# A change to a kernel

A Trainium2 kernel in raw Bass. Each change is traced through the code before it is run; then its result is given, and at the end why.

## The inputs

From the reference program:

~~~python
kernel_name = 'mk_adaln_ffn_d1_seqx_r4_e3015e'
_drawn_inputs = setup_inputs
def setup_inputs(seed: int=0):
    np.random.seed(seed)
    _w = jnp.asarray
    def _rec_inputs():
        import jax
        import jax.numpy as jnp
        _rk = jax.random.key(seed)
        x = -7.109e-05 + 0.9999 * jax.random.normal(jax.random.fold_in(_rk, 1), (64, 64, 1024), jnp.float32)
        _lenS = 64 - jax.random.randint(jax.random.fold_in(_rk, 7), (64,), 0, max(1, 64 // 4) + 1, jnp.int32)
        _lenS2 = 64 - jax.random.randint(jax.random.fold_in(_rk, 8), (64,), 0, max(1, 64 // 4) + 1, jnp.int32)
        itok_B_0_15 = jax.random.randint(jax.random.fold_in(_rk, 11), (64,), 0, 16, jnp.int32)
        return (x, itok_B_0_15)
    x, itok_B_0_15 = _rec_inputs()
    def _L0_cond_setup():
        import jax, jax.numpy as jnp
        import numpy as np
        NUM_CONDITIONS = 16
        IN_CH = 64
        OUT_CH = 64
        B = 64
        T = 1024
        key = jax.random.key(seed)
        k_x, k_w, k_c = jax.random.split(key, 3)
        x = jax.random.normal(k_x, (B, IN_CH, T), dtype=jnp.float32)
        bound = float(np.sqrt(6.0 / IN_CH))
        weights = jax.random.uniform(k_w, (NUM_CONDITIONS, IN_CH, OUT_CH), dtype=jnp.float32, minval=-bound, maxval=bound)
        condition = jax.random.randint(k_c, (B,), 0, NUM_CONDITIONS, dtype=jnp.int64)
        return {'x': x, 'weights': weights, 'condition': condition}
    _L0_cond_all = _L0_cond_setup()
    _L0_cond_in = {k: v for k, v in _L0_cond_all.items() if k in ('weights',)}
    del _L0_cond_all
    def _L0_ffn_setup():
        import jax, jax.numpy as jnp
        import numpy as np
        B, S, D_IN, D_OUT = (2, 512, 1024, 1024)
        E, K, R = (8, 2, 16)
        SCALING = 32.0 / 16.0
        key = jax.random.key(seed)
        ks = jax.random.split(key, 6)
        x = jax.random.normal(ks[0], (B, S, D_IN), dtype=jnp.float32)
        gate_w = jax.random.normal(ks[1], (E, D_IN), dtype=jnp.float32) * 0.02
        base_w = jax.random.normal(ks[2], (D_OUT, D_IN), dtype=jnp.float32) * 0.02
        base_b = jax.random.normal(ks[3], (D_OUT,), dtype=jnp.float32) * 0.02
        lora_A = jax.random.normal(ks[4], (E, R, D_IN), dtype=jnp.float32) * 0.02
        lora_B = jax.random.normal(ks[5], (E, D_OUT, R), dtype=jnp.float32) * 0.02
        return {'x': x, 'gate_w': gate_w, 'base_w': base_w, 'base_b': base_b, 'lora_A': lora_A, 'lora_B': lora_B}
    _L0_ffn_all = _L0_ffn_setup()
    _L0_ffn_in = {k: v for k, v in _L0_ffn_all.items() if k in ('gate_w', 'base_w', 'base_b', 'lora_A', 'lora_B')}
    del _L0_ffn_all
    return {'x': x, 'itok_B_0_15': itok_B_0_15, 'L0_cond_weights': _L0_cond_in['weights'], 'L0_ffn_gate_w': _L0_ffn_in['gate_w'], 'L0_ffn_base_w': _L0_ffn_in['base_w'], 'L0_ffn_base_b': _L0_ffn_in['base_b'], 'L0_ffn_lora_A': _L0_ffn_in['lora_A'], 'L0_ffn_lora_B': _L0_ffn_in['lora_B']}
def setup_inputs(seed=0):
    import zlib
    import numpy as np
    out = dict(_drawn_inputs(seed))
    spreads = {}
    factors = {'L0_ffn_base_b': 4.057}
    for name, (base, spread) in spreads.items():
        noise = np.random.default_rng([zlib.crc32(name.encode()), seed]).standard_normal(out[name].shape)
        drawn = base * np.exp(spread * noise) if base else spread * noise
        out[name] = jnp.asarray(drawn.astype(out[name].dtype))
    for name, factor in factors.items():
        out[name] = (out[name] * factor).astype(out[name].dtype)
    return out
~~~

## The kernel

This version passes the check below.

~~~python
from contextlib import ExitStack
import concourse.bass as bass
from concourse import mybir
ALU = mybir.AluOpType
ACT = mybir.ActivationFunctionType
F32 = mybir.dt.float32
F32R = mybir.dt.float32r
I32 = mybir.dt.int32
U32 = mybir.dt.uint32
AX_X = mybir.AxisListType.X
P = 128
TOP_K = 2
SCALING = 32.0 / 16.0
def adaln_ffn_kernel(
    nc: bass.Bass,
    x: bass.AP,
    condition: bass.AP,
    cond_w: bass.AP,
    proj_w: bass.AP,
    lora_b: bass.AP,
    base_b: bass.AP,
    out: bass.AP,
):
    B, CH, T = x.shape
    O = out.shape[2]
    ER = lora_b.shape[0]
    N = proj_w.shape[1]
    NE = N - O - ER
    RANK = ER // NE
    KT = T // P
    CONDITIONS = cond_w.shape[1] // CH
    PAIRS = B * CH // P
    HALF_K = KT // 2
    assert 2 * CH == P and ER == P and KT % 2 == 0 and PAIRS % 2 == 0 and O % 8 == 0
    BW = (N + 2) // 3 + (N + 2) // 3 % 2
    BANKS = [(0, BW), (BW, 2 * BW), (2 * BW, N)]
    TAIL = O - 2 * BW
    RANKS = (TAIL, TAIL + ER)
    GATES = (TAIL + ER, TAIL + ER + NE)
    STAGES = 4
    x_pairs = x.rearrange("(n two) c t -> n (two c) t", two=2)
    out_pairs = out.rearrange("(n two) c o -> n (two c) o", two=2)
    with ExitStack() as ctx:
        def sb(name, shape, dt):
            return ctx.enter_context(nc.sbuf_tensor(name, shape, dt))
        def sem(name):
            return ctx.enter_context(nc.semaphore(name))
        w_raw = sb("w_raw", [P, STAGES, N], F32)
        w_hi = sb("w_hi", [P, KT, N], F32R)
        w_lo = sb("w_lo", [P, KT, N], F32R)
        lb_raw = sb("lb_raw", [P, O], F32)
        lb_hi = sb("lb_hi", [P, O], F32R)
        lb_lo = sb("lb_lo", [P, O], F32R)
        bias = sb("bias", [P, O], F32)
        cw = sb("cw", [P, cond_w.shape[1]], F32)
        cond_sb = sb("cond_sb", [1, B], I32)
        ident = sb("ident", [P, P], F32)
        earlier = sb("earlier", [P, NE, NE], F32)
        x_sb = sb("x_sb", [P, 2, T], F32)
        w_pair = sb("w_pair", [P, 2, P], F32)
        y_hi = sb("y_hi", [P, 2, KT, P], F32R)
        y_lo = sb("y_lo", [P, 2, KT, P], F32R)
        res = sb("res", [P, 2, O], F32)
        logits_sb = sb("logits_sb", [P, NE], F32)
        top = sb("top", [P, 1], F32)
        below = sb("below", [P, NE], F32)
        exps = sb("exps", [P, NE], F32)
        greater = sb("greater", [P, NE, NE], F32)
        ties = sb("ties", [P, NE, NE], F32)
        rank = sb("rank", [P, NE], F32)
        chosen = sb("chosen", [P, NE], F32)
        sum_exps = sb("sum_exps", [P, 1], F32)
        scale = sb("scale", [P, 1], F32)
        gate = sb("gate", [P, NE], F32)
        low = sb("low", [P, ER], F32)
        lowT_hi = sb("lowT_hi", [P, P], F32R)
        lowT_lo = sb("lowT_lo", [P, P], F32R)
        acc = ctx.enter_context(nc.psum_tensor("acc", [P, 2, 3, 512], F32))
        mixed = ctx.enter_context(nc.psum_tensor("mixed", [P, 2, 512], F32))
        cond_in = sem("cond_in")
        cw_in = sem("cw_in")
        w_in = [sem(f"w_in{i}") for i in range(STAGES)]
        lb_in = sem("lb_in")
        bias_in = sem("bias_in")
        w_hi_ready = sem("w_hi_ready")
        w_ready = sem("w_ready")
        lb_hi_ready = sem("lb_hi_ready")
        lb_ready = sem("lb_ready")
        w_pair_zero = sem("w_pair_zero")
        ident_zero = sem("ident_zero")
        consts_ready = sem("consts_ready")
        x_in = [sem("x_in0"), sem("x_in1")]
        stored = [sem("stored0"), sem("stored1")]
        sel_ready = sem("sel_ready")
        mix_done = sem("mix_done")
        y_hi_ready = sem("y_hi_ready")
        y_ready = sem("y_ready")
        proj_done = sem("proj_done")
        logits_ready = sem("logits_ready")
        top_ready = sem("top_ready")
        below_ready = sem("below_ready")
        exp_ready = sem("exp_ready")
        compared = sem("compared")
        ties_ready = sem("ties_ready")
        ahead_ready = sem("ahead_ready")
        rank_ready = sem("rank_ready")
        chosen_ready = sem("chosen_ready")
        sum_exps_ready = sem("sum_exps_ready")
        scale_ready = sem("scale_ready")
        gate_ready = sem("gate_ready")
        low_ready = sem("low_ready")
        lowT_done = sem("lowT_done")
        lowT_hi_ready = sem("lowT_hi_ready")
        lowT_ready = sem("lowT_ready")
        lora_done = sem("lora_done")
        sum_ready = sem("sum_ready")
        res_ready = sem("res_ready")
        block = ctx.enter_context(nc.Block())
        LOOPS = (PAIRS - 4) // 2
        @block.sync
        def _(sp):
            sp.dma_start(cond_sb[:, :], condition).then_inc(cond_in, 16)
            for half in range(2):
                sp.dma_start(cw[half * CH:(half + 1) * CH, :], cond_w).then_inc(cw_in, 16)
            def load_x(j, c):
                sp.dma_start(x_sb[:, c % 2, :], x_pairs[2 * j + c]).then_inc(x_in[c % 2], 16)
            load_x(0, 0)
            for k in range(KT):
                if k >= STAGES:
                    sp.wait_ge(w_hi_ready, k - STAGES + 1)
                    sp.wait_ge(w_ready, k - STAGES + 1)
                sp.dma_start(w_raw[:, k % STAGES, :], proj_w[k * P:(k + 1) * P, :]).then_inc(w_in[k % STAGES], 16)
                if k == 0:
                    load_x(0, 1)
            sp.dma_start(bias[:, :], base_b.partition_broadcast(P)).then_inc(bias_in, 16)
            sp.dma_start(lb_raw[:, :], lora_b).then_inc(lb_in, 16)
            def step(j, c, first=False, last=False):
                s = 2 * j + c
                if not last:
                    mixed_halves = 2 * s + 2 if type(j) is int else sp.snap(2 * s + 2)
                    sp.wait_ge(sum_ready, s + 1)
                    sp.wait_ge(mix_done, mixed_halves)
                    load_x(j, c + 2)
                if not first:
                    store(j, c - 1)
            def store(j, c):
                sp.wait_ge(res_ready, 2 * j + c + 1)
                sp.dma_start(out_pairs[2 * j + c], res[:, c % 2, :]).then_inc(stored[c % 2], 16)
            step(0, 0, first=True)
            step(0, 1)
            with sp.Fori(0, LOOPS) as j:
                for u in (2, 3):
                    step(j, u)
            for s in (PAIRS - 2, PAIRS - 1):
                step(0, s, last=True)
            store(0, PAIRS - 1)
            for i in range(2):
                sp.wait_ge(stored[i], 16 * (PAIRS // 2))
        @block.gpsimd
        def _(pool):
            nc.gpsimd.memset(w_pair[:, :, :], 0.0).then_inc(w_pair_zero, 1)
            nc.gpsimd.memset(ident[:, :], 0.0).then_inc(ident_zero, 1)
            nc.gpsimd.memset(earlier[:, :, :], 0.0).then_inc(ident_zero, 1)
            pool.wait_ge(ident_zero, 2)
            for e in range(1, NE):
                nc.gpsimd.memset(earlier[:, e, 0:e], 1.0).then_inc(consts_ready, 1)
            nc.gpsimd.affine_select(out=ident[:, :], in_=ident[:, :], compare_op=ALU.not_equal, fill=1.0, base=0,
                                    pattern=[[-1, P]], channel_multiplier=1).then_inc(consts_ready, 1)
            def select(j, c):
                if c >= 2:
                    pool.wait_ge(mix_done, 2 * (2 * j + c) - 2)
                pool.wait_ge(sum_ready, 2 * j + c - 1) if c >= 2 else pool.wait_ge(consts_ready, NE)
                for b in range(2):
                    if b == 1 or c == 1:
                        pool.wait_ge(sel_ready, 2 * (2 * j + c) + b)
                    half = slice(b * CH, (b + 1) * CH)
                    cond = pool.value_load(cond_sb[0:1, bass.ds(4 * j + 2 * c + b, 1)], min_val=0,
                                           max_val=CONDITIONS - 1)
                    nc.gpsimd.tensor_copy(w_pair[half, c % 2, half], cw[half, bass.ds(cond * CH, CH)]) \
                        .then_inc(sel_ready, 1)
            def add_bias(j, c):
                if c >= 2:
                    pool.wait_ge(stored[c % 2], 16 * (j + c // 2))
                pool.wait_ge(x_in[c % 2], 16 * (j + c // 2 + 1))
                pool.wait_ge(sel_ready, 2 * min(PAIRS, 2 * j + c + 2) if type(j) is int else 2 * (2 * j + c + 2))
                nc.gpsimd.tensor_tensor(res[:, c % 2, :], x_sb[:, c % 2, :], bias[:, :], ALU.add).then_inc(sum_ready, 1)
            pool.wait_ge(cond_in, 16)
            pool.wait_ge(cw_in, 32)
            pool.wait_ge(w_pair_zero, 1)
            select(0, 0)
            select(0, 1)
            pool.wait_ge(bias_in, 16)
            add_bias(0, 0)
            select(0, 2)
            add_bias(0, 1)
            select(0, 3)
            with pool.Fori(0, LOOPS) as j:
                for u in (2, 3):
                    add_bias(j, u)
                    select(j, u + 2)
            add_bias(0, PAIRS - 2)
            add_bias(0, PAIRS - 1)
        @block.scalar
        def _(act):
            def y_high(j, c):
                if c >= 2:
                    act.wait_ge(proj_done, 2 * j + c - 1)
                for h in range(2):
                    act.wait_ge(mix_done, 2 * (2 * j + c) + h + 1)
                    nc.scalar.copy(y_hi[:, c % 2, h * HALF_K:(h + 1) * HALF_K, :],
                                   mixed[:, h, :].rearrange("p (k m) -> p k m", m=P)).then_inc(y_hi_ready, 1)
            def gate_exp(j, c):
                act.wait_ge(below_ready, 2 * j + c + 1)
                nc.scalar.activation(exps[:, :], below[:, :], ACT.Exp).then_inc(exp_ready, 1)
            def lowT_high(j, c):
                act.wait_ge(lowT_done, 2 * j + c + 1)
                if c >= 1:
                    act.wait_ge(lora_done, 2 * j + c)
                nc.scalar.copy(lowT_hi[:, :], mixed[:, 0, 0:P]).then_inc(lowT_hi_ready, 1)
            y_high(0, 0)
            for k in range(KT):
                act.wait_ge(w_in[k % STAGES], 16 * (k // STAGES + 1))
                nc.scalar.copy(w_hi[:, k, :], w_raw[:, k % STAGES, :]).then_inc(w_hi_ready, 1)
            act.wait_ge(lb_in, 16)
            nc.scalar.copy(lb_hi[:, :], lb_raw[:, :]).then_inc(lb_hi_ready, 1)
            def step(j, c, first=False, last=False):
                if not first:
                    gate_exp(j, c - 1)
                    lowT_high(j, c - 1)
                if not last:
                    y_high(j, c + 1)
            step(0, 0, first=True)
            step(0, 1)
            with act.Fori(0, LOOPS) as j:
                for u in (2, 3):
                    step(j, u)
            step(0, PAIRS - 2)
            step(0, PAIRS - 1, last=True)
            gate_exp(0, PAIRS - 1)
            lowT_high(0, PAIRS - 1)
        @block.vector
        def _(dve):
            def y_low(j, c):
                for h in range(2):
                    dve.wait_ge(y_hi_ready, 2 * (2 * j + c) + h + 1)
                    ks = slice(h * HALF_K, (h + 1) * HALF_K)
                    nc.vector.tensor_tensor(y_lo[:, c % 2, ks, :], mixed[:, h, :].rearrange("p (k m) -> p k m", m=P),
                                            y_hi[:, c % 2, ks, :].bitcast(F32), ALU.subtract).then_inc(y_ready, 1)
            def gating(j, c):
                n = 2 * j + c + 1
                logits = logits_sb[:, :]
                here = logits.unsqueeze(2).broadcast_to([P, NE, NE])
                other = logits.unsqueeze(1).broadcast_to([P, NE, NE])
                dve.wait_ge(proj_done, n)
                nc.vector.tensor_copy(logits_sb[:, :], acc[:, c % 2, 2, GATES[0]:GATES[1]]).then_inc(logits_ready, 1)
                dve.wait_ge(logits_ready, n)
                nc.vector.reduce_max(top[:, :], logits, AX_X).then_inc(top_ready, 1)
                nc.vector.tensor_tensor(ties[:, :, :], other, here, ALU.is_equal).then_inc(compared, 1)
                dve.wait_ge(top_ready, n)
                nc.vector.tensor_scalar(below[:, :], logits, top[:, :], None, ALU.subtract).then_inc(below_ready, 1)
                nc.vector.tensor_tensor(greater[:, :, :], other, here, ALU.is_gt).then_inc(compared, 1)
                dve.wait_ge(compared, 2 * n)
                nc.vector.tensor_tensor(ties[:, :, :], ties[:, :, :], earlier[:, :, :], ALU.mult) \
                    .then_inc(ties_ready, 1)
                dve.wait_ge(ties_ready, n)
                nc.vector.tensor_tensor(greater[:, :, :], greater[:, :, :], ties[:, :, :], ALU.add) \
                    .then_inc(ahead_ready, 1)
                dve.wait_ge(ahead_ready, n)
                nc.vector.reduce_sum(rank[:, :], greater[:, :, :], AX_X).then_inc(rank_ready, 1)
                dve.wait_ge(rank_ready, n)
                dve.wait_ge(exp_ready, n)
                nc.vector.scalar_tensor_tensor(out=chosen[:, :], in0=rank[:, :], scalar=float(TOP_K), in1=exps[:, :],
                                               op0=ALU.is_lt, op1=ALU.mult).then_inc(chosen_ready, 1)
                dve.wait_ge(chosen_ready, n)
                nc.vector.reduce_sum(sum_exps[:, :], chosen[:, :], AX_X).then_inc(sum_exps_ready, 1)
                dve.wait_ge(sum_exps_ready, n)
                nc.vector.reciprocal(scale[:, :], sum_exps[:, :]).then_inc(scale_ready, 1)
                dve.wait_ge(scale_ready, n)
                nc.vector.tensor_scalar(gate[:, :], chosen[:, :], scale[:, :], SCALING, ALU.mult, ALU.mult) \
                    .then_inc(gate_ready, 1)
                dve.wait_ge(gate_ready, n)
                if c >= 1:
                    dve.wait_ge(lowT_done, n - 1)
                nc.vector.tensor_tensor(low[:, :].rearrange("p (e r) -> p e r", r=RANK),
                                        acc[:, c % 2, 2, RANKS[0]:RANKS[1]].rearrange("p (e r) -> p e r", r=RANK),
                                        gate[:, :].unsqueeze(2).broadcast_to([P, NE, RANK]), ALU.mult) \
                    .then_inc(low_ready, 1)
            def lowT_low(j, c):
                n = 2 * j + c + 1
                dve.wait_ge(lowT_hi_ready, n)
                nc.vector.tensor_tensor(lowT_lo[:, :], mixed[:, 0, 0:P], lowT_hi[:, :].bitcast(F32), ALU.subtract) \
                    .then_inc(lowT_ready, 1)
            def finish(j, c):
                n = 2 * j + c + 1
                dve.wait_ge(lora_done, n)
                dve.wait_ge(sum_ready, n)
                wide = res[:, c % 2, 0:2 * BW].rearrange("p (b m) -> p b m", b=2)
                nc.vector.tensor_tensor(wide, acc[:, c % 2, 0:2, 0:BW], wide, ALU.add)
                tail = res[:, c % 2, 2 * BW:O]
                nc.vector.tensor_tensor(tail, acc[:, c % 2, 2, 0:TAIL], tail, ALU.add).then_inc(res_ready, 1)
            y_low(0, 0)
            for k in range(KT):
                dve.wait_ge(w_hi_ready, k + 1)
                nc.vector.tensor_tensor(w_lo[:, k, :], w_raw[:, k % STAGES, :], w_hi[:, k, :].bitcast(F32),
                                        ALU.subtract).then_inc(w_ready, 1)
            dve.wait_ge(lb_hi_ready, 1)
            nc.vector.tensor_tensor(lb_lo[:, :], lb_raw[:, :], lb_hi[:, :].bitcast(F32), ALU.subtract) \
                .then_inc(lb_ready, 1)
            dve.wait_ge(consts_ready, NE)
            def step(j, c, first=False, last=False):
                if not first:
                    gating(j, c - 1)
                    lowT_low(j, c - 1)
                if not last:
                    y_low(j, c + 1)
                if not first:
                    finish(j, c - 1)
            step(0, 0, first=True)
            step(0, 1)
            with dve.Fori(0, LOOPS) as j:
                for u in (2, 3):
                    step(j, u)
            step(0, PAIRS - 2)
            step(0, PAIRS - 1, last=True)
            gating(0, PAIRS - 1)
            lowT_low(0, PAIRS - 1)
            finish(0, PAIRS - 1)
        @block.tensor
        def _(pe):
            def project(c, k):
                for part, stationary in ((0, y_hi), (1, y_lo)):
                    for b, (lo, hi) in enumerate(BANKS):
                        for moving in (w_hi, w_lo)[:2 - part]:
                            last = nc.tensor.matmul(acc[:, c % 2, b, 0:hi - lo], stationary[:, c % 2, k, :],
                                                    moving[:, k, lo:hi],
                                                    start=(k == 0 and part == 0 and moving is w_hi),
                                                    stop=(k == KT - 1 and part == 1))
                return last
            def mix(j, c, h):
                pair = 2 * j + c
                if h == 0:
                    pe.wait_ge(x_in[c % 2], 16 * (j + c // 2 + 1))
                    pe.wait_ge(sel_ready, 2 * pair + 2)
                for k in range(HALF_K):
                    t = (h * HALF_K + k) * P
                    last = nc.tensor.matmul(mixed[:, h, k * P:(k + 1) * P], x_sb[:, c % 2, t:t + P],
                                            w_pair[:, c % 2, :], start=True, stop=True)
                last.then_inc(mix_done, 1)
            def transpose_low(j, c):
                pe.wait_ge(low_ready, 2 * j + c + 1)
                nc.tensor.transpose(mixed[:, 0, 0:P], low[:, :], ident[:, :]).then_inc(lowT_done, 1)
            def experts(j, c):
                pe.wait_ge(lowT_ready, 2 * j + c + 1)
                for part, stationary in ((0, lowT_hi), (1, lowT_lo)):
                    for b, (lo, hi) in enumerate(BANKS):
                        hi = min(hi, O)
                        for moving in (lb_hi, lb_lo)[:2 - part]:
                            last = nc.tensor.matmul(acc[:, c % 2, b, 0:hi - lo], stationary[:, :], moving[:, lo:hi],
                                                    start=False, stop=(part == 1), skip_group_check=True)
                last.then_inc(lora_done, 1)
            def step(j, c, first=False, last=False):
                s = 2 * j + c
                if c >= 2:
                    pe.wait_ge(res_ready, s - 1)
                for k in range(KT):
                    if k % HALF_K == 0:
                        pe.wait_ge(y_ready, 2 * s + k // HALF_K + 1)
                    if first:
                        pe.wait_ge(w_ready, k + 1)
                    done = project(c, k)
                    if k == KT - 1:
                        done.then_inc(proj_done, 1)
                    if k == 2 and not first:
                        transpose_low(j, c - 1)
                    if k == 3 and not last:
                        if not first:
                            pe.wait_ge(lowT_ready, s)
                        mix(j, c + 1, 0)
                    if k == 4 and not last:
                        mix(j, c + 1, 1)
                    if k == 5 and not first:
                        experts(j, c - 1)
            pe.wait_ge(consts_ready, NE)
            mix(0, 0, 0)
            mix(0, 0, 1)
            step(0, 0, first=True)
            pe.wait_ge(lb_ready, 1)
            step(0, 1)
            with pe.Fori(0, LOOPS) as j:
                for u in (2, 3):
                    step(j, u)
            step(0, PAIRS - 2)
            step(0, PAIRS - 1, last=True)
            transpose_low(0, PAIRS - 1)
            experts(0, PAIRS - 1)
def kernel(**inputs):
    import numpy as np
    import concourse.bacc as bacc
    from concourse.bass_utils import run_bass_kernel_spmd
    x = np.ascontiguousarray(inputs["x"])
    lora_a = np.asarray(inputs["L0_ffn_lora_A"])
    E, R, T = lora_a.shape
    base_w = np.asarray(inputs["L0_ffn_base_w"])
    cond_w = np.asarray(inputs["L0_cond_weights"])
    arrays = {
        "x": x,
        "condition": np.ascontiguousarray(inputs["itok_B_0_15"]).reshape(1, -1),
        "cond_w": np.ascontiguousarray(cond_w.transpose(1, 0, 2)).reshape(cond_w.shape[1], -1),
        "proj_w": np.ascontiguousarray(np.concatenate(
            [base_w, lora_a.reshape(E * R, T), np.asarray(inputs["L0_ffn_gate_w"])]).T),
        "lora_b": np.ascontiguousarray(np.asarray(inputs["L0_ffn_lora_B"]).transpose(0, 2, 1)).reshape(E * R, -1),
        "base_b": np.ascontiguousarray(inputs["L0_ffn_base_b"]),
    }
    nc = bacc.Bacc("TRN2", target_bir_lowering=False, num_devices=1)
    args = [nc.dram_tensor(f"in_{name}", a.shape, mybir.dt.from_np(a.dtype), kind="ExternalInput").ap()
            for name, a in arrays.items()]
    shape = (x.shape[0], x.shape[1], base_w.shape[0])
    out = nc.dram_tensor("out", shape, mybir.dt.float32, kind="ExternalOutput").ap()
    adaln_ffn_kernel(nc, *args, out)
    r = run_bass_kernel_spmd(nc, [{f"in_{name}": a for name, a in arrays.items()}], core_ids=[0])
    return r.results[0]["out"]
~~~

## The check

Each version is built for the chip and then run in the instruction-level simulator with its race detector on. The run must end, and the outputs must be finite and agree with the reference within bounds. A version can fail by a data race, a semaphore race, a deadlock, NaN or inf, wrong values, a read of memory that it has not written, or a refusal by the build. The simulator fills memory that was never written with NaN and refuses most reads of bytes that still belong to an earlier tile.

## Change 1, to the kernel above

~~~diff
--- before.py
+++ after.py
@@ -30,8 +30,7 @@
     KT = T // P
     CONDITIONS = cond_w.shape[1] // CH
     PAIRS = B * CH // P
-    HALF_K = KT // 2
-    assert 2 * CH == P and ER == P and KT % 2 == 0 and PAIRS % 2 == 0 and O % 8 == 0
+    assert 2 * CH == P and ER == P and KT * CH <= 512 and PAIRS % 2 == 0 and O % 8 == 0
     BW = (N + 2) // 3 + (N + 2) // 3 % 2
     BANKS = [(0, BW), (BW, 2 * BW), (2 * BW, N)]
     TAIL = O - 2 * BW
@@ -57,7 +56,7 @@
         ident = sb("ident", [P, P], F32)
         earlier = sb("earlier", [P, NE, NE], F32)
         x_sb = sb("x_sb", [P, 2, T], F32)
-        w_pair = sb("w_pair", [P, 2, P], F32)
+        w_sel = sb("w_sel", [P, 2, CH], F32)
         y_hi = sb("y_hi", [P, 2, KT, P], F32R)
         y_lo = sb("y_lo", [P, 2, KT, P], F32R)
         res = sb("res", [P, 2, O], F32)
@@ -86,7 +85,6 @@
         w_ready = sem("w_ready")
         lb_hi_ready = sem("lb_hi_ready")
         lb_ready = sem("lb_ready")
-        w_pair_zero = sem("w_pair_zero")
         ident_zero = sem("ident_zero")
         consts_ready = sem("consts_ready")
         x_in = [sem("x_in0"), sem("x_in1")]
@@ -137,9 +135,8 @@
             def step(j, c, first=False, last=False):
                 s = 2 * j + c
                 if not last:
-                    mixed_halves = 2 * s + 2 if type(j) is int else sp.snap(2 * s + 2)
                     sp.wait_ge(sum_ready, s + 1)
-                    sp.wait_ge(mix_done, mixed_halves)
+                    sp.wait_ge(mix_done, s + 1)
                     load_x(j, c + 2)
                 if not first:
                     store(j, c - 1)
@@ -158,7 +155,6 @@
                 sp.wait_ge(stored[i], 16 * (PAIRS // 2))
         @block.gpsimd
         def _(pool):
-            nc.gpsimd.memset(w_pair[:, :, :], 0.0).then_inc(w_pair_zero, 1)
             nc.gpsimd.memset(ident[:, :], 0.0).then_inc(ident_zero, 1)
             nc.gpsimd.memset(earlier[:, :, :], 0.0).then_inc(ident_zero, 1)
             pool.wait_ge(ident_zero, 2)
@@ -168,7 +164,7 @@
                                     pattern=[[-1, P]], channel_multiplier=1).then_inc(consts_ready, 1)
             def select(j, c):
                 if c >= 2:
-                    pool.wait_ge(mix_done, 2 * (2 * j + c) - 2)
+                    pool.wait_ge(mix_done, 2 * j + c - 1)
                 pool.wait_ge(sum_ready, 2 * j + c - 1) if c >= 2 else pool.wait_ge(consts_ready, NE)
                 for b in range(2):
                     if b == 1 or c == 1:
@@ -176,7 +172,7 @@
                     half = slice(b * CH, (b + 1) * CH)
                     cond = pool.value_load(cond_sb[0:1, bass.ds(4 * j + 2 * c + b, 1)], min_val=0,
                                            max_val=CONDITIONS - 1)
-                    nc.gpsimd.tensor_copy(w_pair[half, c % 2, half], cw[half, bass.ds(cond * CH, CH)]) \
+                    nc.gpsimd.tensor_copy(w_sel[half, c % 2, :], cw[half, bass.ds(cond * CH, CH)]) \
                         .then_inc(sel_ready, 1)
             def add_bias(j, c):
                 if c >= 2:
@@ -186,7 +182,6 @@
                 nc.gpsimd.tensor_tensor(res[:, c % 2, :], x_sb[:, c % 2, :], bias[:, :], ALU.add).then_inc(sum_ready, 1)
             pool.wait_ge(cond_in, 16)
             pool.wait_ge(cw_in, 32)
-            pool.wait_ge(w_pair_zero, 1)
             select(0, 0)
             select(0, 1)
             pool.wait_ge(bias_in, 16)
@@ -205,10 +200,10 @@
             def y_high(j, c):
                 if c >= 2:
                     act.wait_ge(proj_done, 2 * j + c - 1)
-                for h in range(2):
-                    act.wait_ge(mix_done, 2 * (2 * j + c) + h + 1)
-                    nc.scalar.copy(y_hi[:, c % 2, h * HALF_K:(h + 1) * HALF_K, :],
-                                   mixed[:, h, :].rearrange("p (k m) -> p k m", m=P)).then_inc(y_hi_ready, 1)
+                act.wait_ge(mix_done, 2 * j + c + 1)
+                for b in range(2):
+                    nc.scalar.copy(y_hi[:, c % 2, :, b * CH:(b + 1) * CH],
+                                   mixed[:, b, :].rearrange("p (k m) -> p k m", m=CH)).then_inc(y_hi_ready, 1)
             def gate_exp(j, c):
                 act.wait_ge(below_ready, 2 * j + c + 1)
                 nc.scalar.activation(exps[:, :], below[:, :], ACT.Exp).then_inc(exp_ready, 1)
@@ -241,11 +236,11 @@
         @block.vector
         def _(dve):
             def y_low(j, c):
-                for h in range(2):
-                    dve.wait_ge(y_hi_ready, 2 * (2 * j + c) + h + 1)
-                    ks = slice(h * HALF_K, (h + 1) * HALF_K)
-                    nc.vector.tensor_tensor(y_lo[:, c % 2, ks, :], mixed[:, h, :].rearrange("p (k m) -> p k m", m=P),
-                                            y_hi[:, c % 2, ks, :].bitcast(F32), ALU.subtract).then_inc(y_ready, 1)
+                for b in range(2):
+                    dve.wait_ge(y_hi_ready, 2 * (2 * j + c) + b + 1)
+                    ms = slice(b * CH, (b + 1) * CH)
+                    nc.vector.tensor_tensor(y_lo[:, c % 2, :, ms], mixed[:, b, :].rearrange("p (k m) -> p k m", m=CH),
+                                            y_hi[:, c % 2, :, ms].bitcast(F32), ALU.subtract).then_inc(y_ready, 1)
             def gating(j, c):
                 n = 2 * j + c + 1
                 logits = logits_sb[:, :]
@@ -336,15 +331,15 @@
                                                     start=(k == 0 and part == 0 and moving is w_hi),
                                                     stop=(k == KT - 1 and part == 1))
                 return last
-            def mix(j, c, h):
+            def mix(j, c):
                 pair = 2 * j + c
-                if h == 0:
-                    pe.wait_ge(x_in[c % 2], 16 * (j + c // 2 + 1))
-                    pe.wait_ge(sel_ready, 2 * pair + 2)
-                for k in range(HALF_K):
-                    t = (h * HALF_K + k) * P
-                    last = nc.tensor.matmul(mixed[:, h, k * P:(k + 1) * P], x_sb[:, c % 2, t:t + P],
-                                            w_pair[:, c % 2, :], start=True, stop=True)
+                pe.wait_ge(x_in[c % 2], 16 * (j + c // 2 + 1))
+                pe.wait_ge(sel_ready, 2 * pair + 2)
+                for k in range(KT):
+                    for b in range(2):
+                        rows = slice(b * CH, (b + 1) * CH)
+                        last = nc.tensor.matmul(mixed[:, b, k * CH:(k + 1) * CH], x_sb[rows, c % 2, k * P:(k + 1) * P],
+                                                w_sel[rows, c % 2, :], start=True, stop=True)
                 last.then_inc(mix_done, 1)
             def transpose_low(j, c):
                 pe.wait_ge(low_ready, 2 * j + c + 1)
@@ -362,9 +357,8 @@
                 s = 2 * j + c
                 if c >= 2:
                     pe.wait_ge(res_ready, s - 1)
+                pe.wait_ge(y_ready, 2 * s + 2)
                 for k in range(KT):
-                    if k % HALF_K == 0:
-                        pe.wait_ge(y_ready, 2 * s + k // HALF_K + 1)
                     if first:
                         pe.wait_ge(w_ready, k + 1)
                     done = project(c, k)
@@ -375,14 +369,11 @@
                     if k == 3 and not last:
                         if not first:
                             pe.wait_ge(lowT_ready, s)
-                        mix(j, c + 1, 0)
-                    if k == 4 and not last:
-                        mix(j, c + 1, 1)
+                        mix(j, c + 1)
                     if k == 5 and not first:
                         experts(j, c - 1)
             pe.wait_ge(consts_ready, NE)
-            mix(0, 0, 0)
-            mix(0, 0, 1)
+            mix(0, 0)
             step(0, 0, first=True)
             pe.wait_ge(lb_ready, 1)
             step(0, 1)
~~~

### Trace

1. The hunks in order.
   - Constants: `HALF_K` goes and the assert becomes `KT * CH <= 512`.
   - SBUF: `w_pair [P, 2, P]` becomes `w_sel [P, 2, CH]`.
   - Semaphores: `w_pair_zero` is dropped.
   - sync: `mix_done` threshold `2 * s + 2` becomes `s + 1`; the snap goes.
   - gpsimd: the `w_pair` memset and its wait go; `select` waits `mix_done` at `2 * j + c - 1` and copies into `w_sel[half, c % 2, :]`.
   - scalar: `y_high` waits once, then copies per batch `b` from bank `mixed[:, b, :]` into 64-column slices of `y_hi`.
   - vector: `y_low` does the same into `y_lo`.
   - tensor: `mix` becomes one call of 16 matmuls on 64 partitions each; `y_ready` is waited in full at the start of `step`; one `mix` at `k == 3`.

2. Shapes. T = 1024 gives KT = 8, CH = 64, PAIRS = 32, LOOPS = 14, and KT * CH = 512, so the assert holds. No remaining line of the kernel names `HALF_K`, `w_pair` or `w_pair_zero`: `project`, `experts` and `step` use KT or literals. SBUF shrinks.

3. Are the matmuls the same arithmetic? The old moving operand was block diagonal over two batches. The old output column m of block k was batch m // 64, channel m % 64. Now `x_sb[rows, c % 2, k * P:(k + 1) * P]` is 64 x 128 and `w_sel[rows, c % 2, :]` is 64 x 64, giving 128 x 64 in `mixed[:, b, k * CH:(k + 1) * CH]`. The reader views bank b as (k m) with m = 64 and puts it at `y_hi[:, c % 2, :, b * CH:(b + 1) * CH]`. For b = 1, k = 7: bank columns 448 to 511 go to y_hi block 7, columns 64 to 127. This is the old layout, without the zero products.

4. Is a 64-row operand starting at partition 64 legal, and can the two row tiles collide? The Trainium skill's TensorE page takes the row position from where the operands start and lists 0/32/64/96. Both operands start at 64 for b = 1, and the output starts at partition 0. Its PSUM page warns that different row tiles must not write one bank at the same time. Here b selects the bank: each `mixed[:, b, :]` is 512 fp32, 2 KiB, and `acc` takes six more, eight in all. Row tile 0 writes only bank b = 0 and row tile 64 only b = 1 within `mix`, so the hazard does not arise there.

5. The transpose is the other writer of mixed bank 0, with all 128 rows. In step s it runs at `k == 2`; `mix(j, c + 1)` at `k == 3` follows `pe.wait_ge(lowT_ready, s)`, an increment from DVE after it read that bank, itself after ACT's `lowT_hi_ready`. In the reverse direction, step s + 1 begins with `y_ready` at 2s + 4, so that mix has completed and been read by both engines before the next transpose. The last `transpose_low(0, 31)` follows `experts(0, 30)`, which waited `lowT_ready` 31. Closed.

6. Do `start=True` matmuls in a shared bank damage each other? Each clears the bank's bits and overwrites its own 64 columns, and no mixed column accumulates across these instructions, so the cleared bits cost no data.

7. Could mix overwrite bank 1 before its old reader finishes? Formerly bank 1 was written at `k == 4`, after the second `y_ready` wait. Now the wait `2 * s + 2` stands before k = 0. At s = 0: 2, both halves of pair 0. At s = 16: 34. At s = 30: 62, then mix of pair 31. All reads of pair s are complete by then.

8. ACT against DVE. ACT copies bank 0, increments to 2n + 1, then copies bank 1. DVE with b = 0 waits for 2n + 1 and reads bank 0 while ACT is on bank 1: distinct banks. In SBUF, ACT writes columns 64 to 127 of each k block while DVE reads 0 to 63 of each. These interleave in address range, with block pitch 128, but share no byte. DVE b = 1 waits 2n + 2. PE then waits `y_ready` 2n + 2, so it sees both y_hi and y_lo, which are now produced column half by column half.

9. Slot reuse of y_hi and y_lo: pair n waits `proj_done` at n - 1, meaning pair n - 2 is projected, before ACT's first copy; DVE's y_lo write follows ACT's increment. Good for n = 2 (value 1) through n = 31 (value 30).

10. `mix_done` now counts one per pair, on the final matmul; matmuls complete in program order per the Trainium skill. ACT for pair n waits n + 1. SP reloading x slot s % 2 waits s + 1: s = 0 waits 1, s = 29 waits 30. Pool `select` of pair n waits n - 1: n = 2 waits 1, mix of pair 0 complete; n = 31 waits 30. Every threshold matches the new count, and no user keeps the doubled one. The loop expressions have the same form as those given to `sum_ready` on the same engines. All increments come from PE alone.

11. Who writes w_sel before the first read? `select` with b = 0 and b = 1 covers partitions 0 to 63 and 64 to 127, all 64 columns, and mix waits `sel_ready` at 2 * pair + 2: 2 for pair 0, 64 for pair 31. No zeros are needed. With the memset gone, `select(0, 0)` still waits `cond_in`, `cw_in` and `consts_ready`; source and target partitions agree.

12. Could the earlier full `y_ready` wait close a cycle? Step s + 1 needs y_low(s + 1), which needs DVE gating(s - 1) and lowT_low(s - 1), then ACT y_high(s + 1), then mix(s + 1). Mix was issued in step s at k = 3, after the transpose at k = 2. gating(s - 1) needs `proj_done` s, from step s - 1. `res_ready` s for step s + 1 comes from finish(s - 1), after experts(s - 1) at k = 5 of step s. Nothing there needs step s + 1. At startup, mix(0, 0) precedes step 0, and ACT and DVE both begin with pair 0. Pool's select(0, 2) waits `mix_done` 1 only. No cycle.

13. Remaining operand rules: DVE reads one PSUM tensor and one SBUF tensor; the `bitcast(F32)` of a strided view keeps element size; F32R is still written by ACT and DVE.

14. Weighing: no fault was found. The riskiest new access is the pair of row-tile matmuls into PSUM, closed by `mixed[:, b, k * CH:(k + 1) * CH]`, which gives each row tile its own bank; next is the interleaved y_hi halves, byte-disjoint. The forecast is a pass.

Verdict before the run: it passes the check (chance of passing: 87 in 100).

### Result

The version passed the check.

## Why change 1 passed

A near version failed with a data race:

~~~text
PsumBankConflict: PSUM bank conflict (core 0): Activation READ(mixed) and the earlier PE WRITE(mixed) both use PSUM bank 6, partitions 0-31, and nothing orders them: the earlier instruction is PE instruction #9 and engine Activation is only synchronized with PE instructions through #8.
Prior Instruction I-854 :  PE Matmult out=[dt.float32@mixed_set+256:[[1024, 128], [1, 64]]] in=[dt.float32@w_pair_set:[[256, 64], [1, 64]], dt.float32@x_sb_set+512:[[2048, 64], [1, 128]]] start_tensor_calc=True stop_tensor_calc=True tile_size=(64, 128) tile_position=(0, 0) 
[cut]
~~~

From that version to this one (the hunks that bear on the fault; 8 others are left out):

~~~diff
--- before.py
+++ after.py
@@ -206,8 +201,8 @@
                 if c >= 2:
                     act.wait_ge(proj_done, 2 * j + c - 1)
-                for h in range(2):
-                    act.wait_ge(mix_done, 2 * (2 * j + c) + h + 1)
-                    nc.scalar.copy(y_hi[:, c % 2, h * HALF_K:(h + 1) * HALF_K, :],
-                                   mixed[:, h, :].rearrange("p (k m) -> p k m", m=P)).then_inc(y_hi_ready, 1)
+                act.wait_ge(mix_done, 2 * j + c + 1)
+                for b in range(2):
+                    nc.scalar.copy(y_hi[:, c % 2, :, b * CH:(b + 1) * CH],
+                                   mixed[:, b, :].rearrange("p (k m) -> p k m", m=CH)).then_inc(y_hi_ready, 1)
             def gate_exp(j, c):
                 act.wait_ge(below_ready, 2 * j + c + 1)
@@ -242,9 +237,9 @@
         def _(dve):
             def y_low(j, c):
-                for h in range(2):
-                    dve.wait_ge(y_hi_ready, 2 * (2 * j + c) + h + 1)
-                    ks = slice(h * HALF_K, (h + 1) * HALF_K)
-                    nc.vector.tensor_tensor(y_lo[:, c % 2, ks, :], mixed[:, h, :].rearrange("p (k m) -> p k m", m=P),
-                                            y_hi[:, c % 2, ks, :].bitcast(F32), ALU.subtract).then_inc(y_ready, 1)
+                for b in range(2):
+                    dve.wait_ge(y_hi_ready, 2 * (2 * j + c) + b + 1)
+                    ms = slice(b * CH, (b + 1) * CH)
+                    nc.vector.tensor_tensor(y_lo[:, c % 2, :, ms], mixed[:, b, :].rearrange("p (k m) -> p k m", m=CH),
+                                            y_hi[:, c % 2, :, ms].bitcast(F32), ALU.subtract).then_inc(y_ready, 1)
             def gating(j, c):
                 n = 2 * j + c + 1
@@ -337,15 +332,13 @@
                                                     stop=(k == KT - 1 and part == 1))
                 return last
-            def mix(j, c, h):
+            def mix(j, c):
                 pair = 2 * j + c
-                if h == 0:
-                    pe.wait_ge(x_in[c % 2], 16 * (j + c // 2 + 1))
-                    pe.wait_ge(sel_ready, 2 * pair + 2)
-                for k in range(HALF_K):
-                    t = (h * HALF_K + k) * P
+                pe.wait_ge(x_in[c % 2], 16 * (j + c // 2 + 1))
+                pe.wait_ge(sel_ready, 2 * pair + 2)
+                for k in range(KT):
                     for b in range(2):
-                        half = slice(b * CH, (b + 1) * CH)
-                        last = nc.tensor.matmul(mixed[:, b, h*256+k * CH:h*256+(k + 1) * CH], x_sb[half, c % 2, t:t + P],
-                                            w_pair[half, c % 2, half], start=True, stop=True)
+                        rows = slice(b * CH, (b + 1) * CH)
+                        last = nc.tensor.matmul(mixed[:, b, k * CH:(k + 1) * CH], x_sb[rows, c % 2, k * P:(k + 1) * P],
+                                                w_sel[rows, c % 2, :], start=True, stop=True)
                 last.then_inc(mix_done, 1)
             def transpose_low(j, c):
@@ -365,7 +358,6 @@
                 if c >= 2:
                     pe.wait_ge(res_ready, s - 1)
+                pe.wait_ge(y_ready, 2 * s + 2)
                 for k in range(KT):
-                    if k % HALF_K == 0:
-                        pe.wait_ge(y_ready, 2 * s + k // HALF_K + 1)
                     if first:
                         pe.wait_ge(w_ready, k + 1)
@@ -378,12 +370,9 @@
                         if not first:
                             pe.wait_ge(lowT_ready, s)
-                        mix(j, c + 1, 0)
-                    if k == 4 and not last:
-                        mix(j, c + 1, 1)
+                        mix(j, c + 1)
                     if k == 5 and not first:
                         experts(j, c - 1)
             pe.wait_ge(consts_ready, NE)
-            mix(0, 0, 0)
-            mix(0, 0, 1)
+            mix(0, 0)
             step(0, 0, first=True)
             pe.wait_ge(lb_ready, 1)
~~~

Each `mix` matmul now contracts 64 partitions and writes 64 columns, and one call fills both `mixed` banks. The easiest break was letting ScalarE read a bank before all of its writers had finished.

The near version shows that break. Its `mix` was still called twice per pair, and each call wrote both banks at `h*256+k * CH`. Its ScalarE still waited `2 * (2 * j + c) + h + 1` and then copied the whole bank `mixed[:, h, :]`. The first call issues 4 × 2 = 8 matmuls, and its increment releases the read of bank 0. The message names PE instruction #9, at `mixed_set+256`: the second call's first write (h = 1, k = 0, b = 0), again in bank 0. ScalarE was synchronized only through #8. The rule, stated by the message and by the Trainium skill's PSUM page, is that two engines' accesses to one bank and quadrant need an order.

Here one call issues all 16 matmuls and increments on the last. `act.wait_ge(mix_done, 2 * j + c + 1)` stands before both copies. VectorE follows through `y_hi_ready`, and `pe.wait_ge(y_ready, 2 * s + 2)` keeps the next pair's mix behind both readers.

The layout agrees too: bank b holds batch b and is read with `m=CH` into columns `b * CH:(b + 1) * CH`.

The trace in hindsight. The forecast was right. Steps 7, 8 and 10 decided it: the single count per pair, the full-bank reads behind it, and the `y_ready` wait before the banks are rewritten. Step 4 gave each row tile its own bank.

Step 12 is false where it says "Pool's select(0,2) waits `mix_done` 1 only". That call also waits `sum_ready` at 1, and `sel_ready` at 5 before its second half. The `sum_ready` increment comes from `add_bias(0, 0)`, issued earlier on the same queue, so no cycle follows. Step 10 is false where it says that the loop expressions have the form of those given to `sum_ready` on the same engines: ScalarE never waits `sum_ready`, and its `2 * j + c + 1` has the form of its own `below_ready` wait. The thresholds in that step are still right.

The result settles the simulator's view of the startup order, the layout and the thresholds. It does not show how the chip runs the two row tiles; for that the argument rests on the skill's bank rule.

To carry over. When a matmul split makes each producer call write into several PSUM banks, check that the reader's semaphore count covers the last write to every bank it reads, and that each row tile keeps a bank of its own or has a wait or an explicit drain between its writes and those of another row tile in the same bank and quadrant.
